# Embedding gather, pairwise dot interactions and three-layer MLP over a batch

A Trainium2 kernel in raw Bass, and a series of changes to it. Each change is traced through the code, then its result is given.

The kernel scores 2048 samples in eight groups of 256, after a prologue that splits seven small tables and the first layer's weights into float32r high and low parts. GpSimd gathers 19 embedding rows per sample by indirect DMA, and PE picks the other seven by matmuls against `onehot`, a ring of three slots that VectorE builds. PE transposes the rows toward `ET`, forms the pairwise products, transposes them by way of `G` and `Z` into `zT_hi` and `zT_lo`, and runs the three layers `L1`, `L2` and `L3`. ScalarE and VectorE empty the eight PSUM banks, and `fill` interleaves the next group's picks and transposes with the current group. Counting semaphores order it all: `bank_full` and `bank_empty` for each bank, with thresholds from `BEFORE` and `PER_GROUP` (for `bank_full`, `FULL_BEFORE` and `FULL_PER_GROUP`), and `onehot_ready`, `onehot_used`, `lo_ready` and others for the buffers.

## The inputs

The reference program's inputs, by name, type and shape:

~~~text
r_dense_features: float32 [2048, 128]
ids: int32 [2048, 26]
tbl_0: float32 [1000, 128]
tbl_1: float32 [1000, 128]
tbl_2: float32 [12500, 128]
tbl_3: float32 [1250, 128]
tbl_4: float32 [125000, 128]
tbl_5: float32 [1250, 128]
tbl_6: float32 [1250, 128]
tbl_7: float32 [1000, 128]
tbl_8: float32 [12500, 128]
tbl_9: float32 [1000, 128]
tbl_10: float32 [12500, 128]
tbl_11: float32 [1000, 128]
tbl_12: float32 [12500, 128]
tbl_13: float32 [1000, 128]
tbl_14: float32 [1000, 128]
tbl_15: float32 [12500, 128]
tbl_16: float32 [1000, 128]
tbl_17: float32 [12500, 128]
tbl_18: float32 [1000, 128]
tbl_19: float32 [1000, 128]
tbl_20: float32 [12500, 128]
tbl_21: float32 [1250, 128]
tbl_22: float32 [12500, 128]
tbl_23: float32 [1000, 128]
tbl_24: float32 [1000, 128]
tbl_25: float32 [1000, 128]
W_top1: float32 [607, 512]
b_top1: float32 [512]
W_top2: float32 [512, 256]
b_top2: float32 [256]
W_top3: float32 [256, 1]
~~~

## The kernel

This version passes the check below.

~~~python
from contextlib import ExitStack
import concourse.bass as bass
from concourse import mybir
F32 = mybir.dt.float32
F32R = mybir.dt.float32r
I32 = mybir.dt.int32
U32 = mybir.dt.uint32
ALU = mybir.AluOpType
ACT = mybir.ActivationFunctionType
P = 128
BATCH = 2048
D = 128
NF = 26
GROUP = 256
NGROUP = BATCH // GROUP
TILES = GROUP // P
NJ, NP = 4, 64
NQ = NP // TILES
SLOTS = NF + 1
ROWS = NJ * SLOTS - 1
VOCAB = [1000, 1000, 12500, 1250, 125000, 1250, 1250, 1000, 12500, 1000, 12500, 1000, 12500,
         1000, 1000, 12500, 1000, 12500, 1000, 1000, 12500, 1250, 12500, 1000, 1000, 1000]
NX = 7
SMALL = 1000
VC = 8
VP = SMALL // VC
PICKED = [f for f in range(NF) if VOCAB[f] == SMALL][:NX]
GATHERED = [f for f in range(NF) if f not in PICKED]
NG = len(GATHERED)
ORDER = GATHERED + PICKED
MAIN = [range(0, 12, 2), range(1, 12, 2)]
REST = [range(12, NF, 2), range(13, NF, 2)]
def runs(slots):
    return sum(NF - s for s in slots)
NMAIN, NREST = [runs(m) for m in MAIN], [runs(r) for r in REST]
CHUNK = [NMAIN[0], NMAIN[1], NP + NREST[1]]
ZCOLS = NMAIN[0] + CHUNK[2]
REST_ROWS = [(0, NP), (NP, CHUNK[2])]
OFF = [runs(MAIN[s % 2][:s // 2]) if s in MAIN[s % 2] else
       NMAIN[0] + NP * (s % 2) + runs(range(REST[s % 2][0], s, 2)) for s in range(NF)]
H1, H2 = 512, 256
M1, M2 = H1 // P, H2 // P
RING = 3
STAGE = 3
HALF = (NX + 1) // 2
TRUNS = [(s, min(4, NG + 1 - s)) for s in range(0, NG + 1, 4)]
TUNITS = [(t, s, n) for t in range(TILES) for s, n in TRUNS]
GUNITS = NP // 4
GTUNITS = [list(range(s, min(s + 8, NF), 2)) for s in range(0, NF, 8)]
PICK_UNITS = [list(range(k, min(k + 2, NX))) for k in range(0, NX, 2)]
FILL = {"G": [0], "L1X": [], "GT": [1, 2], "ZT": [3, 4], "L1": [5], "L2": [6]}
NT = len(TRUNS)
T_FILL = {"L1": range(NT // 2), "L2": range(NT // 2, NT)}
PROLOGUE_T = [range(0), range(0), range(0, 2), range(2, 3), range(3, 4), range(4, NT), range(0)]
LATE = 5
MIDDLE = 2
E0, E1, G0, G1, T0, T1, H0, H1B = range(8)
BANK = {("PICK", u): (E0, E1)[u % 2] for u in range(len(PICK_UNITS))}
BANK |= {("T", u): (T0, T1, G0, G1)[u % 4] for u in range(NT)}
BANK |= {("G", u): (T0, T1, G0, G1)[u % 4] for u in range(GUNITS)}
BANK |= {("T", u): (E0, E1, H0, H1B)[(u - NT) % 4] for u in range(NT, 2 * NT)}
BANK |= {("GT", u): (T0, T1, G0, G1)[u % 4] for u in range(len(GTUNITS))}
BANK |= {("ZT", 0): T0, ("ZT", 1): T1, ("L1", 0): H0, ("L1", 1): H1B, ("L2", 0): H0, ("L2", 1): H1B, ("L3", 0): H0}
USES = list(BANK)
AHEAD = (GUNITS // TILES - 2, GUNITS // TILES - 2)
BEFORE = {use: sum(BANK[o] == BANK[use] for o in USES[:n]) for n, use in enumerate(USES)}
PER_GROUP = [sum(BANK[o] == b for o in USES) for b in range(8)]
FULL_BEFORE = {use: sum(BANK[o] == BANK[use] and o[0] != "PICK" for o in USES[:n]) for n, use in enumerate(USES)}
FULL_PER_GROUP = [sum(BANK[o] == b and o[0] != "PICK" for o in USES) for b in range(8)]
def gram_steps(units):
    steps = []
    for u in units:
        steps += [(v, j) for v, j in ((u, 3), (u - 1, 1), (u, 2), (u - 1, 0)) if v in units]
    return steps + [(units[-1], 1), (units[-1], 0)]
GRAM_STEPS = [gram_steps(range(n)) + gram_steps(range(n, GUNITS)) for n in AHEAD]
def build(nc, dense, idx, rows, gathered_tables, picked_tables, w1p, w1a, w1b, b1, w2, b2, w3,
          ident_in, vid_in, y):
    with ExitStack() as ctx:
        def sb(name, shape, dt=F32):
            return ctx.enter_context(nc.sbuf_tensor(name, shape, dt))
        def sem(name):
            return ctx.enter_context(nc.semaphore(name))
        idx_sb = [sb(f"idx{h}", [P, TILES, NG], U32) for h in (0, 1)]
        dense_sb = [sb(f"dense{h}", [P, TILES, D]) for h in (0, 1)]
        rows_sb = [sb(f"rows{q}", [P, HALF, GROUP], I32) for q in (0, 1)]
        E = sb("E", [P, 2 * TILES, NG, D])
        ET = sb("ET", [P, NP, NJ, SLOTS])
        shared = sb("shared", [P, max(STAGE * VC * D, NF * NP + NJ * ZCOLS)])
        raw = shared[:, 0:STAGE * VC * D].rearrange("p (n m) -> p n m", n=STAGE)
        G = shared[0:ROWS, 0:NF * NP].rearrange("q (f p) -> q f p", p=NP)
        Z = shared[:, NF * NP:NF * NP + NJ * ZCOLS].rearrange("p (j m) -> p j m", j=NJ)
        y_row = sb("y_row", [1, 2, GROUP])
        table_hi = sb("table_hi", [P, NX, VC * D], F32R)
        table_lo = sb("table_lo", [P, NX, VC * D], F32R)
        onehot = sb("onehot", [P, RING, VC, GROUP], F32R)
        zT_hi = sb("zT_hi", [P, len(CHUNK), GROUP], F32R)
        zT_lo = sb("zT_lo", [P, len(CHUNK), GROUP], F32R)
        xT_hi = sb("xT_hi", [P, GROUP], F32R)
        xT_lo = sb("xT_lo", [P, GROUP], F32R)
        h1T = sb("h1T", [P, M1, GROUP])
        h2T = sb("h2T", [P, M2, GROUP])
        ident = sb("ident", [P, P])
        vid = sb("vid", [P, VC])
        w1p_hi = sb("w1p_hi", [P, len(CHUNK), H1], F32R)
        w1p_lo = sb("w1p_lo", [P, len(CHUNK), H1], F32R)
        w1d_hi = sb("w1d_hi", [P, H1], F32R)
        w1d_lo = sb("w1d_lo", [P, H1], F32R)
        w1_raw = E[:, 2 * TILES - 1, :, :].rearrange("p a b -> p (a b)")
        w1p_raw = w1_raw[:, 0:len(CHUNK) * H1].rearrange("p (c m) -> p c m", c=len(CHUNK))
        w1a_raw = w1_raw[:, 3 * H1:4 * H1]
        w1b_raw = h1T[:, 0:2, :].rearrange("p a b -> p (a b)")
        w2_sb = sb("w2_sb", [P, M1, H2])
        w3_sb = sb("w3_sb", [P, M2])
        b1_sb = sb("b1_sb", [P, M1])
        b2_sb = sb("b2_sb", [P, M2])
        bank = [ctx.enter_context(nc.psum_tensor(f"bank_{n}", [P, 512], F32))
                for n in ("E0", "E1", "G0", "G1", "T0", "T1", "H0", "H1")]
        consts_loaded = sem("consts_loaded")
        weights_loaded = sem("weights_loaded")
        w1_loaded = sem("w1_loaded")
        idx_loaded = [sem(f"idx_loaded{h}") for h in (0, 1)]
        dense_loaded = [sem(f"dense_loaded{h}") for h in (0, 1)]
        rows_loaded = [sem(f"rows_loaded{q}") for q in (0, 1)]
        raw_loaded = [sem(f"raw_loaded{n}") for n in range(STAGE)]
        gathered = [[sem(f"gathered{n}_{k}") for k in range(len(TRUNS))] for n in range(2 * TILES)]
        hi_ready = sem("hi_ready")
        lo_ready = sem("lo_ready")
        w1d_sum = sem("w1d_sum")
        w1_hi_ready = sem("w1_hi_ready")
        w1_ready = sem("w1_ready")
        z_hi_ready = sem("z_hi_ready")
        x_lo_ready = sem("x_lo_ready")
        onehot_ready = sem("onehot_ready")
        onehot_used = sem("onehot_used")
        bank_full = [sem(f"bank_full{b}") for b in range(8)]
        bank_empty = [sem(f"bank_empty{b}") for b in range(8)]
        pe_turns = sem("pe_turns")
        pool_turns = sem("pool_turns")
        block_copied = sem("block_copied")
        y_stored = [sem(f"y_stored{h}") for h in (0, 1)]
        block = ctx.enter_context(nc.Block())
        def wait_empty(eng, use, i, h):
            b = BANK[use]
            eng.wait_ge(bank_empty[b], i * (2 * PER_GROUP[b]) + (h * PER_GROUP[b] + BEFORE[use] + 1))
        def wait_copied(eng, uses, i, h):
            for use in {BANK[u]: u for u in uses}.values():
                b = BANK[use]
                eng.wait_ge(bank_empty[b], i * (2 * PER_GROUP[b]) + (h * PER_GROUP[b] + BEFORE[use] + 2))
        def wait_full(eng, use, i, h):
            b = BANK[use]
            n = FULL_PER_GROUP[b]
            eng.wait_ge(bank_full[b], i * (2 * n) + (h * n + FULL_BEFORE[use] + 1))
        def picked(i, h, k):
            return i * (2 * NX) + (h * NX + k + 1)
        def blocks_until(h, step):
            return sum(j > 0 for _, j in GRAM_STEPS[h][:GRAM_STEPS[h].index(step) + 1])
        def zt_main():
            return bank[BANK["ZT", 0]][0:NMAIN[0], :].rearrange("m (j a p) -> m a j p", j=NJ, a=2)
        def zt_rest(a):
            r0, r1 = REST_ROWS[a]
            return bank[BANK["ZT", 1]][r0:r1, :].rearrange("m (j a p) -> m a j p", j=NJ, a=2)[:, a, :, :]
        def group_no(i, h):
            return i * 2 + h
        def et_slots(tile, s, n):
            return ET[:, NQ * tile:NQ * (tile + 1), :, s:s + n].rearrange("d q j f -> d f j q")
        @block.sync
        def _(sync):
            def load_gather_inputs(i, h):
                g = group_no(i, h)
                sync.dma_start(idx_sb[h][:, :, :],
                               idx[bass.ds(g * TILES, TILES), :, :].rearrange("t p f -> p t f")
                               ).then_inc(idx_loaded[h], 16)
                sync.dma_start(dense_sb[h][:, :, :],
                               dense[bass.ds(g * TILES, TILES), :, :].rearrange("t p d -> p t d")
                               ).then_inc(dense_loaded[h], 16)
            def load_rows(i, h, first=False):
                for q in (0, 1):
                    tables = range(q * HALF, min((q + 1) * HALF, NX))
                    if not first:
                        sync.wait_ge(onehot_ready, picked(i, h - 1, tables[-1]))
                    src = rows[:, tables[0]:tables[-1] + 1, bass.ds(group_no(i, h) * GROUP, GROUP)]
                    sync.dma_start(rows_sb[q][:, 0:len(tables), :], src.to_broadcast([P, len(tables), GROUP])
                                   ).then_inc(rows_loaded[q], 16)
            def load_raw(n):
                if n >= STAGE:
                    sync.wait_ge(lo_ready, n - STAGE + 1)
                src = picked_tables[n].rearrange("(p c) d -> p (c d)", c=VC)
                for a, b in ((0, 112), (112, VP)):
                    sync.dma_start(raw[a:b, n % STAGE, :], src[a:b, :]).then_inc(raw_loaded[n % STAGE], 16)
            load_gather_inputs(0, 0)
            load_raw(0)
            load_rows(0, 0, first=True)
            load_raw(1)
            load_raw(2)
            load_gather_inputs(0, 1)
            for n in range(3, NX):
                load_raw(n)
            load_rows(0, 1)
            with sync.Fori(1, NGROUP // 2) as i:
                for h in (0, 1):
                    wait_full(sync, ("T", len(TUNITS) - 1), i - 1, h)
                    load_gather_inputs(i, h)
                    load_rows(i, h)
            for h in (0, 1):
                sync.wait_ge(y_stored[h], NGROUP // 2 * 16 + 1)
        @block.gpsimd
        def _(pool):
            with pool.Fori(0, NGROUP // 2) as i:
                for h in (0, 1):
                    pool.wait_ge(idx_loaded[h], i * 16 + 16)
                    pool.sem_inc(pool_turns, 1)
                    for t in range(TILES):
                        if (h, t) == (1, TILES - 1):
                            pool.wait_ge(w1_ready, 1)
                        for run, (s, n) in enumerate(TRUNS):
                            for table in range(max(s, 1) - 1, s + n - 1):
                                pool.indirect_dma_start(
                                    out=E[:, h * TILES + t, table, :], out_offset=None,
                                    in_=gathered_tables[table],
                                    in_offset=bass.IndirectOffsetOnAxis(ap=idx_sb[h][:, t, table:table + 1], axis=0),
                                ).then_inc(gathered[h * TILES + t][run], 16)
        @block.tensor
        def _(pe):
            def pick(k, i, h, first=False):
                use = ("PICK", k // 2)
                pe.wait_ge(onehot_ready, picked(i, h, k))
                if k % 2 == 0 and not first:
                    wait_empty(pe, use, i, h)
                for c in range(VC):
                    for part in (table_hi, table_lo):
                        last = nc.tensor.matmul(
                            bank[BANK[use]][:, (k % 2) * GROUP:(k % 2 + 1) * GROUP],
                            part[0:VP, k, c * D:(c + 1) * D], onehot[0:VP, k % RING, c, :],
                            start=(c == 0 and part is table_hi), stop=(c == VC - 1 and part is table_lo))
                last.then_inc(onehot_used, 1)
            def fill(stage, i, h, more):
                if more:
                    for k in FILL[stage]:
                        pick(k, i, h + 1)
                    transpose_rows(T_FILL.get(stage, ()), i, h + 1)
            def transpose_rows(units, i, h):
                i, h = (i + 1, 0) if h == 2 else (i, h)
                for u in units:
                    t, s, n = TUNITS[u]
                    if s == 0:
                        pe.wait_ge(dense_loaded[h], i * 16 + 16)
                    tables = n - (s == 0)
                    pe.wait_ge(gathered[h * TILES + t][s // 4], i * (16 * tables) + 16 * tables)
                    wait_empty(pe, ("T", u), i, h)
                    b = BANK["T", u]
                    for k in range(n):
                        src = dense_sb[h][:, t, :] if s + k == 0 else E[:, h * TILES + t, s + k - 1, :]
                        last = nc.tensor.transpose(bank[b][:, k * P:(k + 1) * P], src, ident[:, :])
                    last.then_inc(bank_full[b], 1)
            def gram(units, i, h):
                for u in units:
                    t, first = divmod(u, GUNITS // TILES)
                    if u == 0:
                        wait_copied(pe, [("PICK", n) for n in range(len(PICK_UNITS))], i, h)
                    if first == 0:
                        wait_copied(pe, [("T", n) for n, unit in enumerate(TUNITS) if unit[0] == t], i, h)
                    b = BANK["G", u]
                    wait_empty(pe, ("G", u), i, h)
                    for k in range(4):
                        p = 4 * u + k
                        last = nc.tensor.matmul(
                            bank[b][0:ROWS, k * NJ * NF:(k + 1) * NJ * NF].rearrange("m (j f) -> m j f", j=NJ),
                            ET[:, p, :, :].rearrange("d j s -> d (j s)")[:, 1:], ET[:, p, :, 0:NF],
                            start=True, stop=True)
                    last.then_inc(bank_full[b], 1)
            def l1_out(m):
                return bank[BANK["L1", m // 2]][:, (m % 2) * GROUP:(m % 2 + 1) * GROUP]
            def group(i, h, more=True):
                gram(range(AHEAD[h]), i, h)
                transpose_rows(range(NT, 2 * NT), i, h)
                gram(range(AHEAD[h], GUNITS), i, h)
                fill("G", i, h, more)
                pe.wait_ge(weights_loaded, 16 * 4)
                pe.wait_ge(w1_ready, 1)
                pe.wait_ge(x_lo_ready, i * 2 + (h + 1))
                for u in (0, 1):
                    wait_empty(pe, ("L1", u), i, h)
                    for m in (2 * u, 2 * u + 1):
                        for n, (w, x) in enumerate(((w1d_hi, xT_hi), (w1d_hi, xT_lo), (w1d_lo, xT_hi))):
                            nc.tensor.matmul(l1_out(m), w[:, m * P:(m + 1) * P], x[:, :],
                                             start=(m % 2 == 0 and n == 0), stop=False)
                fill("L1X", i, h, more)
                wait_copied(pe, [("G", u) for u in range(GUNITS)], i, h)
                for u, slots in enumerate(GTUNITS):
                    b = BANK["GT", u]
                    wait_empty(pe, ("GT", u), i, h)
                    pe.sem_inc(pe_turns, 1)
                    for k, s in enumerate(slots):
                        last = nc.tensor.transpose(bank[b][:, k * NJ * SLOTS:k * NJ * SLOTS + ROWS],
                                                   G[:, s:s + 2, :].rearrange("q f p -> q (f p)"),
                                                   ident[0:ROWS, 0:ROWS])
                    last.then_inc(bank_full[b], 1)
                fill("GT", i, h, more)
                wait_copied(pe, [("GT", u) for u in range(len(GTUNITS))], i, h)
                pe.sem_inc(pe_turns, 1)
                for u, (c0, n) in enumerate(((0, NMAIN[0]), (NMAIN[0], CHUNK[2]))):
                    b = BANK["ZT", u]
                    for j in range(NJ):
                        last = nc.tensor.transpose(bank[b][0:n, j * P:(j + 1) * P], Z[:, j, c0:c0 + n], ident[:, :])
                    last.then_inc(bank_full[b], 1)
                fill("ZT", i, h, more)
                pe.wait_ge(z_hi_ready, i * 4 + (2 * h + 1))
                for m in range(M1):
                    cols = slice(m * P, (m + 1) * P)
                    for c, n in enumerate(CHUNK):
                        if (m, c) == (0, 2):
                            pe.wait_ge(z_hi_ready, i * 4 + (2 * h + 2))
                        for w in (w1p_hi, w1p_lo):
                            nc.tensor.matmul(l1_out(m), w[0:n, c, cols], zT_hi[0:n, c, :], start=False, stop=False)
                    if m == 0:
                        wait_copied(pe, [("ZT", 0), ("ZT", 1)], i, h)
                    for c, n in enumerate(CHUNK):
                        last = nc.tensor.matmul(l1_out(m), w1p_hi[0:n, c, cols], zT_lo[0:n, c, :], start=False,
                                                stop=(m % 2 == 1 and c == len(CHUNK) - 1))
                    if m % 2:
                        last.then_inc(bank_full[BANK["L1", m // 2]], 1)
                fill("L1", i, h, more)
                for u in range(M2):
                    b = BANK["L2", u]
                    for c in range(M1):
                        if u == 0 and c % 2 == 0:
                            wait_copied(pe, [("L1", c // 2)], i, h)
                        last = nc.tensor.matmul(bank[b][:, 0:GROUP], w2_sb[:, c, u * P:(u + 1) * P], h1T[:, c, :],
                                                start=(c == 0), stop=(c == M1 - 1))
                    last.then_inc(bank_full[b], 1)
                fill("L2", i, h, more)
                b = BANK["L3", 0]
                for c in range(M2):
                    wait_copied(pe, [("L2", c)], i, h)
                    last = nc.tensor.matmul(bank[b][0:1, 0:GROUP], w3_sb[:, c:c + 1], h2T[:, c, :],
                                            start=(c == 0), stop=(c == M2 - 1))
                last.then_inc(bank_full[b], 1)
            for k in range(NX):
                pe.wait_ge(lo_ready, k + 1)
                pick(k, 0, 0, first=(k // 2 < 2))
                if k == 0:
                    pe.wait_ge(consts_loaded, 16 * 2)
                transpose_rows(PROLOGUE_T[k], 0, 0)
            with pe.Fori(0, NGROUP // 2 - 1) as i:
                group(i, 0)
                group(i, 1)
            group(NGROUP // 2 - 1, 0)
            group(NGROUP // 2 - 1, 1, more=False)
        @block.scalar
        def _(act):
            def copy_rows(units, i, h):
                i, h = (i + 1, 0) if h == 2 else (i, h)
                for u in units:
                    if TUNITS[u][1] // 4 % 2:
                        continue
                    t, s, n = TUNITS[u]
                    b = BANK["T", u]
                    wait_full(act, ("T", u), i, h)
                    if s == 0:
                        nc.scalar.activation(xT_hi[:, :].rearrange("d (j t q) -> d j t q", j=NJ, t=TILES)[:, :, t, :],
                                             bank[b][:, 0:P].rearrange("d (j q) -> d j q", j=NJ), ACT.Copy)
                    nc.scalar.activation(et_slots(t, s, n),
                                         bank[b][:, 0:n * P].rearrange("d (f j q) -> d f j q", f=n, j=NJ),
                                         ACT.Copy).then_inc(bank_empty[b], 1)
            def copy_picked(unit, i, h):
                ks = PICK_UNITS[unit]
                b = BANK["PICK", unit]
                act.wait_ge(onehot_used, picked(i, h, ks[-1]))
                s, n = NG + 1 + ks[0], len(ks)
                nc.scalar.activation(ET[:, :, :, s:s + n].rearrange("d p j f -> d f j p"),
                                     bank[b][:, 0:n * GROUP].rearrange("d (f j p) -> d f j p", f=n, j=NJ),
                                     ACT.Copy).then_inc(bank_empty[b], 1)
            def fill(stage, i, h, more):
                if more:
                    for unit, ks in enumerate(PICK_UNITS):
                        if ks[-1] in FILL[stage]:
                            copy_picked(unit, i, h + 1)
                    copy_rows(T_FILL.get(stage, ()), i, h + 1)
            def copy_gram(units, i, h):
                for u, j in gram_steps(units):
                    b = BANK["G", u]
                    rows = SLOTS * j + NF
                    src = bank[b][0:rows, 0:4 * NJ * NF].rearrange("m (k j f) -> m k j f", k=4, j=NJ)
                    if j == NJ - 1:
                        wait_full(act, ("G", u), i, h)
                    else:
                        act.wait_ge(block_copied, i * (2 * (NJ - 1) * GUNITS)
                                    + (h * (NJ - 1) * GUNITS + blocks_until(h, (u, j + 1))))
                    nc.scalar.activation(G[0:rows, :, 4 * u:4 * u + 4].rearrange("m f k -> m k f"), src[:, :, j, :],
                                         ACT.Copy).then_inc(block_copied if j else bank_empty[b], 1)
            def group(i, h, more=True):
                copy_gram(range(AHEAD[h]), i, h)
                copy_rows(range(NT, 2 * NT), i, h)
                copy_gram(range(AHEAD[h], GUNITS), i, h)
                fill("G", i, h, more)
                fill("L1X", i, h, more)
                for u, slots in enumerate(GTUNITS):
                    b = BANK["GT", u]
                    wait_full(act, ("GT", u), i, h)
                    for k, s in enumerate(slots):
                        for a in (0, 1):
                            src = bank[b][NP * a:NP * (a + 1), k * NJ * SLOTS:(k + 1) * NJ * SLOTS].rearrange(
                                "p (j f) -> p j f", j=NJ)
                            last = nc.scalar.activation(
                                Z[NP * a:NP * (a + 1), :, OFF[s + a]:OFF[s + a] + NF - s - a],
                                src[:, :, s + a:NF], ACT.Copy)
                    last.then_inc(bank_empty[b], 1)
                fill("GT", i, h, more)
                wait_full(act, ("ZT", 0), i, h)
                n = NMAIN[0]
                nc.scalar.activation(zT_hi[0:n, 0:2, :].rearrange("m a (j p) -> m a j p", j=NJ),
                                     zt_main(), ACT.Copy).then_inc(z_hi_ready, 1)
                wait_full(act, ("ZT", 1), i, h)
                for a, (r0, r1) in enumerate(REST_ROWS):
                    last = nc.scalar.activation(zT_hi[r0:r1, 2, :].rearrange("m (j p) -> m j p", j=NJ),
                                                zt_rest(a), ACT.Copy)
                last.then_inc(z_hi_ready, 1)
                fill("ZT", i, h, more)
                b = BANK["L1", 0]
                wait_full(act, ("L1", 0), i, h)
                for m in (0, 1):
                    last = nc.scalar.activation(h1T[:, m, :], bank[b][:, m * GROUP:(m + 1) * GROUP], ACT.Relu,
                                                bias=b1_sb[:, m:m + 1])
                last.then_inc(bank_empty[b], 1)
                fill("L1", i, h, more)
                b = BANK["L2", 0]
                wait_full(act, ("L2", 0), i, h)
                nc.scalar.activation(h2T[:, 0, :], bank[b][:, 0:GROUP], ACT.Relu,
                                     bias=b2_sb[:, 0:1]).then_inc(bank_empty[b], 1)
                fill("L2", i, h, more)
                b = BANK["L3", 0]
                wait_full(act, ("L3", 0), i, h)
                act.wait_ge(y_stored[h], i * 16 + 1)
                nc.scalar.activation(y_row[:, h, :].rearrange("a (t j q) -> a j t q", t=TILES, j=NJ),
                                     bank[b][0:1, 0:GROUP].rearrange("a (j t q) -> a j t q", j=NJ, t=TILES),
                                     ACT.Copy).then_inc(bank_empty[b], 1)
                wait_copied(act, [("L3", 0)], i, h)
                act.dma_start(y[bass.ds(group_no(i, h) * GROUP, GROUP)].rearrange("(a s) -> a s", a=1),
                              y_row[:, h, :]).then_inc(y_stored[h], 16)
            act.dma_start(vid[:, :], vid_in).then_inc(consts_loaded, 16)
            act.dma_start(ident[:, :], ident_in).then_inc(consts_loaded, 16)
            for b in range(8):
                act.sem_inc(bank_empty[b], 1)
            for h in (0, 1):
                act.sem_inc(y_stored[h], 1)
            act.dma_start(b1_sb[:, :], b1).then_inc(weights_loaded, 16)
            act.dma_start(b2_sb[:, :], b2).then_inc(weights_loaded, 16)
            act.dma_start(w3_sb[:, :], w3).then_inc(weights_loaded, 16)
            for n in range(NX):
                act.wait_ge(raw_loaded[n % STAGE], 32 * (n // STAGE + 1))
                nc.scalar.activation(table_hi[0:VP, n, :], raw[0:VP, n % STAGE, :], ACT.Copy).then_inc(hi_ready, 1)
                if n == 1:
                    act.dma_start(w1p_raw[:, :, :], w1p.rearrange("(c p) m -> p c m", p=P)).then_inc(w1_loaded, 16)
                    act.dma_start(w1a_raw, w1a).then_inc(w1_loaded, 16)
                    act.dma_start(w1b_raw, w1b).then_inc(w1_loaded, 16)
                    act.dma_start(w2_sb[:, :, :], w2.rearrange("(c p) m -> p c m", p=P)).then_inc(weights_loaded, 16)
                if n == NX - 2:
                    act.wait_ge(w1_loaded, 16 * 3)
                    nc.scalar.activation(w1p_hi[:, :, :], w1p_raw[:, :, :], ACT.Copy).then_inc(w1_hi_ready, 1)
                for unit, ks in enumerate(PICK_UNITS):
                    if ks[-1] == n - 1:
                        copy_picked(unit, 0, 0)
                if n > 0:
                    copy_rows(PROLOGUE_T[n - 1], 0, 0)
            copy_picked(len(PICK_UNITS) - 1, 0, 0)
            copy_rows(PROLOGUE_T[NX - 1], 0, 0)
            act.wait_ge(w1d_sum, 1)
            nc.scalar.activation(w1d_hi[:, :], w1a_raw, ACT.Copy).then_inc(w1_hi_ready, 1)
            with act.Fori(0, NGROUP // 2 - 1) as i:
                group(i, 0)
                group(i, 1)
            group(NGROUP // 2 - 1, 0)
            group(NGROUP // 2 - 1, 1, more=False)
        @block.vector
        def _(dve):
            def make_onehot(k, i, h, first=False):
                q = k // HALF
                if k % HALF == 0:
                    dve.wait_ge(rows_loaded[q], i * 32 + 16 * (h + 1))
                if k >= RING:
                    dve.wait_ge(onehot_used, picked(i, h, k - RING))
                elif not first:
                    dve.wait_ge(onehot_used, picked(i, h - 1, k + RING if k + RING < NX else k))
                for c in range(VC):
                    last = nc.vector.tensor_scalar(onehot[0:VP, k % RING, c, :], rows_sb[q][0:VP, k % HALF, :],
                                                   vid[0:VP, c:c + 1], None, op0=ALU.is_equal)
                last.then_inc(onehot_ready, 1)
            def copy_rows(units, i, h):
                i, h = (i + 1, 0) if h == 2 else (i, h)
                for u in units:
                    if TUNITS[u][1] // 4 % 2 == 0:
                        continue
                    t, s, n = TUNITS[u]
                    b = BANK["T", u]
                    wait_full(dve, ("T", u), i, h)
                    nc.vector.tensor_copy(et_slots(t, s, n),
                                          bank[b][:, 0:n * P].rearrange("d (f j q) -> d f j q", f=n, j=NJ)
                                          ).then_inc(bank_empty[b], 1)
            def group(i, h, more=True):
                if more:
                    for k in range(MIDDLE):
                        make_onehot(k, i, h + 1)
                copy_rows(range(NT, 2 * NT), i, h)
                wait_copied(dve, [("T", u) for u, (_, s, _) in enumerate(TUNITS) if s == 0], i, h)
                nc.vector.tensor_tensor(xT_lo[:, :].rearrange("d (j p) -> d j p", j=NJ),
                                        ET[:, :, :, 0].rearrange("d p j -> d j p"),
                                        xT_hi[:, :].bitcast(F32).rearrange("d (j p) -> d j p", j=NJ),
                                        op=ALU.subtract).then_inc(x_lo_ready, 1)
                if more:
                    for k in range(MIDDLE, LATE):
                        make_onehot(k, i, h + 1)
                dve.wait_ge(z_hi_ready, i * 4 + (2 * h + 1))
                n = NMAIN[0]
                nc.vector.tensor_tensor(zT_lo[0:n, 0:2, :].rearrange("m a (j p) -> m a j p", j=NJ), zt_main(),
                                        zT_hi[0:n, 0:2, :].bitcast(F32).rearrange("m a (j p) -> m a j p", j=NJ),
                                        op=ALU.subtract).then_inc(bank_empty[BANK["ZT", 0]], 1)
                dve.wait_ge(z_hi_ready, i * 4 + (2 * h + 2))
                for a, (r0, r1) in enumerate(REST_ROWS):
                    last = nc.vector.tensor_tensor(zT_lo[r0:r1, 2, :].rearrange("m (j p) -> m j p", j=NJ), zt_rest(a),
                                                   zT_hi[r0:r1, 2, :].bitcast(F32).rearrange("m (j p) -> m j p", j=NJ),
                                                   op=ALU.subtract)
                last.then_inc(bank_empty[BANK["ZT", 1]], 1)
                if more:
                    for k in range(LATE, NX):
                        make_onehot(k, i, h + 1)
                b = BANK["L1", 1]
                wait_full(dve, ("L1", 1), i, h)
                for m in (2, 3):
                    last = nc.vector.tensor_scalar(h1T[:, m, :], bank[b][:, (m - 2) * GROUP:(m - 1) * GROUP],
                                                   b1_sb[:, m:m + 1], 0.0, op0=ALU.add, op1=ALU.max)
                last.then_inc(bank_empty[b], 1)
                if more:
                    copy_rows(T_FILL["L1"], i, h + 1)
                b = BANK["L2", 1]
                wait_full(dve, ("L2", 1), i, h)
                nc.vector.tensor_scalar(h2T[:, 1, :], bank[b][:, 0:GROUP], b2_sb[:, 1:2], 0.0,
                                        op0=ALU.add, op1=ALU.max).then_inc(bank_empty[b], 1)
                if more:
                    copy_rows(T_FILL["L2"], i, h + 1)
            dve.wait_ge(consts_loaded, 32)
            for n in range(NX):
                make_onehot(n, 0, 0, first=True)
                dve.wait_ge(hi_ready, n + 1)
                nc.vector.tensor_tensor(table_lo[0:VP, n, :], raw[0:VP, n % STAGE, :],
                                        table_hi[0:VP, n, :].bitcast(F32), op=ALU.subtract).then_inc(lo_ready, 1)
                if n > 0:
                    copy_rows(PROLOGUE_T[n - 1], 0, 0)
            copy_rows(PROLOGUE_T[NX - 1], 0, 0)
            dve.wait_ge(w1_loaded, 16 * 3)
            nc.vector.tensor_tensor(w1a_raw, w1a_raw, w1b_raw, op=ALU.add).then_inc(w1d_sum, 1)
            dve.wait_ge(lo_ready, NX)
            nc.vector.memset(Z[:, :, :], 0.0)
            dve.wait_ge(w1_hi_ready, 1)
            nc.vector.tensor_tensor(w1p_lo[:, :, :], w1p_raw[:, :, :], w1p_hi[:, :, :].bitcast(F32), op=ALU.subtract)
            dve.wait_ge(w1_hi_ready, 2)
            nc.vector.tensor_tensor(w1d_lo[:, :], w1a_raw, w1d_hi[:, :].bitcast(F32),
                                    op=ALU.subtract).then_inc(w1_ready, 1)
            with dve.Fori(0, NGROUP // 2 - 1) as i:
                group(i, 0)
                group(i, 1)
            group(NGROUP // 2 - 1, 0)
            group(NGROUP // 2 - 1, 1, more=False)
def _pair_row(a, b):
    f, g = min(a, b), max(a, b)
    return D + NF + f * (2 * NF - f - 1) // 2 + g - f - 1
def kernel(**inputs):
    import numpy as np
    import concourse.bacc as bacc
    from concourse.bass_utils import run_bass_kernel_spmd
    ids = np.ascontiguousarray(inputs["ids"])
    w1 = np.ascontiguousarray(inputs["W_top1"])
    w1p = np.zeros((len(CHUNK) * P, H1), w1.dtype)
    for a in range(NF):
        pairs = [D + ORDER[b] if a == 0 else _pair_row(ORDER[a - 1], ORDER[b]) for b in range(a, NF)]
        if a in MAIN[a % 2]:
            first = P * (a % 2) + OFF[a]
        else:
            first = 2 * P + OFF[a] - NMAIN[0]
        w1p[first:first + len(pairs)] = w1[pairs]
    vid = (VC * np.arange(P)[:, None] + np.arange(VC)[None, :]).astype(np.float32)
    host = {
        "dense": np.ascontiguousarray(inputs["r_dense_features"]).reshape(BATCH // P, P, D),
        "idx": np.ascontiguousarray(ids[:, GATHERED]).reshape(BATCH // P, P, NG),
        "rows": np.ascontiguousarray(ids[:, PICKED].T.reshape(NX, NGROUP, TILES, NJ, NQ).transpose(0, 1, 3, 2, 4)
                                     ).reshape(1, NX, BATCH),
        "w1p": w1p,
        "w1a": np.ascontiguousarray(w1[:D]),
        "w1b": np.ascontiguousarray(w1[-D:]),
        "b1": np.ascontiguousarray(np.asarray(inputs["b_top1"]).reshape(M1, P).T),
        "w2": np.ascontiguousarray(inputs["W_top2"]),
        "b2": np.ascontiguousarray(np.asarray(inputs["b_top2"]).reshape(M2, P).T),
        "w3": np.ascontiguousarray(np.asarray(inputs["W_top3"]).reshape(M2, P).T),
        "ident": np.eye(P, dtype=np.float32),
        "vid": vid,
    }
    for f in range(NF):
        host[f"tbl_{f}"] = np.ascontiguousarray(inputs[f"tbl_{f}"])
    nc = bacc.Bacc("TRN2", target_bir_lowering=False, num_devices=1)
    ap = {k: nc.dram_tensor(f"in_{k}", a.shape, mybir.dt.from_np(a.dtype), kind="ExternalInput").ap()
          for k, a in host.items()}
    y = nc.dram_tensor("y", (BATCH,), F32, kind="ExternalOutput").ap()
    build(nc, ap["dense"], ap["idx"].bitcast(U32), ap["rows"],
          [ap[f"tbl_{f}"] for f in GATHERED], [ap[f"tbl_{f}"] for f in PICKED],
          ap["w1p"], ap["w1a"], ap["w1b"], ap["b1"], ap["w2"], ap["b2"], ap["w3"], ap["ident"], ap["vid"], y)
    r = run_bass_kernel_spmd(nc, [{f"in_{k}": a for k, a in host.items()}], core_ids=[0])
    return r.results[0]["y"].reshape(BATCH, 1)
~~~

## The check

Each version is built for the chip and then run in the instruction-level simulator with its race detector on. The run must end, and the outputs must be finite and agree with the reference within bounds. A version can fail by a data race (a PSUM bank conflict among them), a semaphore race, a deadlock, NaN or inf, wrong values, a read of memory that it has not written, or a refusal by the build. The simulator fills memory that was never written with NaN and refuses most reads of bytes that still belong to an earlier tile.

## Change 1, to the kernel above

This one passes the check and is taken as given; a later change starts from it.

~~~diff
--- before.py
+++ after.py
@@ -137,6 +137,8 @@
         pe_turns = sem("pe_turns")
         pool_turns = sem("pool_turns")
         block_copied = sem("block_copied")
+        h2_first = sem("h2_first")
+        h2_weighted = sem("h2_weighted")
         y_stored = [sem(f"y_stored{h}") for h in (0, 1)]
         block = ctx.enter_context(nc.Block())
         def wait_empty(eng, use, i, h):
@@ -159,6 +161,19 @@
         def zt_rest(a):
             r0, r1 = REST_ROWS[a]
             return bank[BANK["ZT", 1]][r0:r1, :].rearrange("m (j a p) -> m a j p", j=NJ, a=2)[:, a, :, :]
+        def dot_units(engine, more):
+            return [u for u in range(len(GTUNITS)) if (0 if more else u % 2) == engine]
+        def copy_dots(eng, copy, units, i, h):
+            for u in units:
+                b = BANK["GT", u]
+                wait_full(eng, ("GT", u), i, h)
+                for k, s in enumerate(GTUNITS[u]):
+                    for a in (0, 1):
+                        src = bank[b][NP * a:NP * (a + 1), k * NJ * SLOTS:(k + 1) * NJ * SLOTS].rearrange(
+                            "p (j f) -> p j f", j=NJ)
+                        last = copy(Z[NP * a:NP * (a + 1), :, OFF[s + a]:OFF[s + a] + NF - s - a],
+                                    src[:, :, s + a:NF])
+                last.then_inc(bank_empty[b], 1)
         def group_no(i, h):
             return i * 2 + h
         def et_slots(tile, s, n):
~~~

## Change 2, on top of change 1

~~~diff
--- before.py
+++ after.py
@@ -99,6 +99,7 @@
         xT_lo = sb("xT_lo", [P, GROUP], F32R)
         h1T = sb("h1T", [P, M1, GROUP])
         h2T = sb("h2T", [P, M2, GROUP])
+        ones = sb("ones", [P, 1])
         ident = sb("ident", [P, P])
         vid = sb("vid", [P, VC])
         w1p_hi = sb("w1p_hi", [P, len(CHUNK), H1], F32R)
@@ -250,9 +251,9 @@
                 last.then_inc(onehot_used, 1)
             def fill(stage, i, h, more):
                 if more:
+                    transpose_rows(T_FILL.get(stage, ()), i, h + 1)
                     for k in FILL[stage]:
                         pick(k, i, h + 1)
-                    transpose_rows(T_FILL.get(stage, ()), i, h + 1)
             def transpose_rows(units, i, h):
                 i, h = (i + 1, 0) if h == 2 else (i, h)
                 for u in units:
@@ -270,12 +271,12 @@
             def gram(units, i, h):
                 for u in units:
                     t, first = divmod(u, GUNITS // TILES)
-                    if u == 0:
-                        wait_copied(pe, [("PICK", n) for n in range(len(PICK_UNITS))], i, h)
                     if first == 0:
                         wait_copied(pe, [("T", n) for n, unit in enumerate(TUNITS) if unit[0] == t], i, h)
                     b = BANK["G", u]
                     wait_empty(pe, ("G", u), i, h)
+                    if u == 0:
+                        wait_copied(pe, [("PICK", n) for n in range(len(PICK_UNITS))], i, h)
                     for k in range(4):
                         p = 4 * u + k
                         last = nc.tensor.matmul(
@@ -344,12 +345,10 @@
                                                 start=(c == 0), stop=(c == M1 - 1))
                     last.then_inc(bank_full[b], 1)
                 fill("L2", i, h, more)
+                pe.wait_ge(h2_weighted, i * 2 + (h + 1))
                 b = BANK["L3", 0]
-                for c in range(M2):
-                    wait_copied(pe, [("L2", c)], i, h)
-                    last = nc.tensor.matmul(bank[b][0:1, 0:GROUP], w3_sb[:, c:c + 1], h2T[:, c, :],
-                                            start=(c == 0), stop=(c == M2 - 1))
-                last.then_inc(bank_full[b], 1)
+                nc.tensor.matmul(bank[b][0:1, 0:GROUP], ones[:, :], h2T[:, 1, :], start=True, stop=True
+                                 ).then_inc(bank_full[b], 1)
             for k in range(NX):
                 pe.wait_ge(lo_ready, k + 1)
                 pick(k, 0, 0, first=(k // 2 < 2))
@@ -387,10 +386,10 @@
                                      ACT.Copy).then_inc(bank_empty[b], 1)
             def fill(stage, i, h, more):
                 if more:
+                    copy_rows(T_FILL.get(stage, ()), i, h + 1)
                     for unit, ks in enumerate(PICK_UNITS):
                         if ks[-1] in FILL[stage]:
                             copy_picked(unit, i, h + 1)
-                    copy_rows(T_FILL.get(stage, ()), i, h + 1)
             def copy_gram(units, i, h):
                 for u, j in gram_steps(units):
                     b = BANK["G", u]
@@ -409,17 +408,7 @@
                 copy_gram(range(AHEAD[h], GUNITS), i, h)
                 fill("G", i, h, more)
                 fill("L1X", i, h, more)
-                for u, slots in enumerate(GTUNITS):
-                    b = BANK["GT", u]
-                    wait_full(act, ("GT", u), i, h)
-                    for k, s in enumerate(slots):
-                        for a in (0, 1):
-                            src = bank[b][NP * a:NP * (a + 1), k * NJ * SLOTS:(k + 1) * NJ * SLOTS].rearrange(
-                                "p (j f) -> p j f", j=NJ)
-                            last = nc.scalar.activation(
-                                Z[NP * a:NP * (a + 1), :, OFF[s + a]:OFF[s + a] + NF - s - a],
-                                src[:, :, s + a:NF], ACT.Copy)
-                    last.then_inc(bank_empty[b], 1)
+                copy_dots(act, lambda out, in_: nc.scalar.activation(out, in_, ACT.Copy), dot_units(0, more), i, h)
                 fill("GT", i, h, more)
                 wait_full(act, ("ZT", 0), i, h)
                 n = NMAIN[0]
@@ -495,7 +484,7 @@
                 if k >= RING:
                     dve.wait_ge(onehot_used, picked(i, h, k - RING))
                 elif not first:
-                    dve.wait_ge(onehot_used, picked(i, h - 1, k + RING if k + RING < NX else k))
+                    dve.wait_ge(onehot_used, picked(i, h - 1, range(k, NX, RING)[-1]))
                 for c in range(VC):
                     last = nc.vector.tensor_scalar(onehot[0:VP, k % RING, c, :], rows_sb[q][0:VP, k % HALF, :],
                                                    vid[0:VP, c:c + 1], None, op0=ALU.is_equal)
@@ -524,6 +513,7 @@
                 if more:
                     for k in range(MIDDLE, LATE):
                         make_onehot(k, i, h + 1)
+                copy_dots(dve, nc.vector.tensor_copy, dot_units(1, more), i, h)
                 dve.wait_ge(z_hi_ready, i * 4 + (2 * h + 1))
                 n = NMAIN[0]
                 nc.vector.tensor_tensor(zT_lo[0:n, 0:2, :].rearrange("m a (j p) -> m a j p", j=NJ), zt_main(),
@@ -546,12 +536,20 @@
                 last.then_inc(bank_empty[b], 1)
                 if more:
                     copy_rows(T_FILL["L1"], i, h + 1)
+                wait_copied(dve, [("L2", 0)], i, h)
+                nc.vector.tensor_scalar(h2T[:, 0, :], h2T[:, 0, :], w3_sb[:, 0:1], None, op0=ALU.mult
+                                        ).then_inc(h2_first, 1)
                 b = BANK["L2", 1]
                 wait_full(dve, ("L2", 1), i, h)
                 nc.vector.tensor_scalar(h2T[:, 1, :], bank[b][:, 0:GROUP], b2_sb[:, 1:2], 0.0,
                                         op0=ALU.add, op1=ALU.max).then_inc(bank_empty[b], 1)
+                dve.wait_ge(h2_first, i * 2 + (h + 1))
+                wait_copied(dve, [("L2", 1)], i, h)
+                nc.vector.scalar_tensor_tensor(h2T[:, 1, :], h2T[:, 1, :], w3_sb[:, 1:2], h2T[:, 0, :],
+                                               op0=ALU.mult, op1=ALU.add).then_inc(h2_weighted, 1)
                 if more:
                     copy_rows(T_FILL["L2"], i, h + 1)
+            nc.vector.memset(ones[:, :], 1.0)
             dve.wait_ge(consts_loaded, 32)
             for n in range(NX):
                 make_onehot(n, 0, 0, first=True)
~~~

The change reorders `fill`, shares the last group's `GT` copies between ScalarE and VectorE, applies `w3_sb` on VectorE before a `ones` matmul, and alters the `onehot` wait. Two things are to be checked: whether `make_onehot` refills a slot only after the last pick that reads it, and whether each `GT` unit is copied into `Z` by exactly one engine for both values of `more`.

`RING` is 3, so slot 0 of `onehot` serves tables 0, 3 and 6, slot 1 serves 1 and 4, and slot 2 serves 2 and 5. `range(k, NX, RING)[-1]` is therefore 6, 4 or 5, and each `pick` raises `onehot_used` once, on its last matmul. For `k >= RING` the wait names pick `k - RING`, the slot's previous reader. Each refill follows its last reader even with pick 6 after the transposes. PE reaches pick 6 before its wait on `h2_weighted`, so no circle forms.

`dot_units(0, True)` lists all four units and `dot_units(1, True)` none. With `more=False` ScalarE takes 0 and 2, in banks T0 and G0, and VectorE takes 1 and 3, in T1 and G1. Each unit raises `bank_empty` once, as PE's wait for `GT` counts.

`h2_first` and the two `L2` waits order the in-place updates of `h2T`. The last update raises `h2_weighted`, for which PE's matmul against `ones` waits. The moved `PICK` wait in `gram` still precedes every matmul of unit 0.

Verdict: it passes the check.

Result: the version passed the check.

## Change 3, to the kernel above

~~~diff
--- before.py
+++ after.py
@@ -548,7 +548,6 @@
             copy_rows(PROLOGUE_T[NX - 1], 0, 0)
             dve.wait_ge(w1_loaded, 16 * 3)
             nc.vector.tensor_tensor(w1a_raw, w1a_raw, w1b_raw, op=ALU.add).then_inc(w1d_sum, 1)
-            dve.wait_ge(lo_ready, NX)
             nc.vector.memset(Z[:, :, :], 0.0)
             dve.wait_ge(w1_hi_ready, 1)
             nc.vector.tensor_tensor(w1p_lo[:, :, :], w1p_raw[:, :, :], w1p_hi[:, :, :].bitcast(F32), op=ALU.subtract)
~~~

The change removes VectorE's wait on `lo_ready` that stood before the memset of `Z`. Two things are to be checked: whether VectorE's own reads of `raw` for `table_lo` are ordered before the memset of the overlapping bytes of `shared`, and whether the DMA writes of `raw` and ScalarE's reads of it for `table_hi` are finished before that memset by the waits that remain.

`Z` starts at column `NF * NP` = 1664 of `shared` and holds `NJ * ZCOLS` = 956 columns, up to 2619. A `raw` stage is 1024 columns, so `Z` overlaps stage 1 (1024 to 2047) and stage 2 (2048 to 3071). VectorE's last reads there are for table 4 in stage 1 and table 5 in stage 2. Of the remaining waits, the one that reaches furthest is VectorE's copy of `T` unit 3, which PE transposed after `pe.wait_ge(lo_ready, k + 1)` with `k` = 4. That covers tables 0 to 4. No wait covers the subtraction for table 5, which raises `lo_ready` to 6, so the memset of `Z` is unordered against that read of `shared`.

VectorE waits for `hi_ready` 7, so all seven ScalarE reads are finished, and each followed its full `raw_loaded` count. This place holds.

On a chip eleven VectorE instructions stand between the read and the memset in a strict FIFO queue, but the check asks for a wait between them even so.

Verdict: it fails with a data race.

Result: the version failed with a data race.

~~~text
RaceCondition: Single-core race (core 0)
WRITE(shared) without proper synchronization with prior op READ(shared) which is DVE instruction #55, but this WRITE is only synchronized with DVE instructions through #46.
Prior Instruction I-3379 : DVE TensorTensor wait:S[hi_ready]>=6 out=[dt.float32r@table_lo_set+5120:[[7168, 125], [1, 1024]]] in=[dt.float32@shared_set+2048:[[3072, 125], [1, 1024]], dt.float32@table_hi_set+5120:[[7168, 125], [1, 1024]]] op=AluOpType.subtract  update:S[lo_ready]++1
Current Instruction I-3395 : DVE Memset out=[dt.float32@shared_set+1664:[[3072, 128], [1, 956]]] mode=Const constant=0 
~~~

## Change 4, to the kernel above

~~~diff
--- before.py
+++ after.py
@@ -99,6 +99,7 @@
         xT_lo = sb("xT_lo", [P, GROUP], F32R)
         h1T = sb("h1T", [P, M1, GROUP])
         h2T = sb("h2T", [P, M2, GROUP])
+        ones = sb("ones", [P, 1])
         ident = sb("ident", [P, P])
         vid = sb("vid", [P, VC])
         w1p_hi = sb("w1p_hi", [P, len(CHUNK), H1], F32R)
@@ -137,6 +138,8 @@
         pe_turns = sem("pe_turns")
         pool_turns = sem("pool_turns")
         block_copied = sem("block_copied")
+        h2_first = sem("h2_first")
+        h2_weighted = sem("h2_weighted")
         y_stored = [sem(f"y_stored{h}") for h in (0, 1)]
         block = ctx.enter_context(nc.Block())
         def wait_empty(eng, use, i, h):
@@ -329,12 +332,10 @@
                                                 start=(c == 0), stop=(c == M1 - 1))
                     last.then_inc(bank_full[b], 1)
                 fill("L2", i, h, more)
+                pe.wait_ge(h2_weighted, i * 2 + (h + 1))
                 b = BANK["L3", 0]
-                for c in range(M2):
-                    wait_copied(pe, [("L2", c)], i, h)
-                    last = nc.tensor.matmul(bank[b][0:1, 0:GROUP], w3_sb[:, c:c + 1], h2T[:, c, :],
-                                            start=(c == 0), stop=(c == M2 - 1))
-                last.then_inc(bank_full[b], 1)
+                nc.tensor.matmul(bank[b][0:1, 0:GROUP], ones[:, :], h2T[:, 1, :], start=True, stop=True
+                                 ).then_inc(bank_full[b], 1)
             for k in range(NX):
                 pe.wait_ge(lo_ready, k + 1)
                 pick(k, 0, 0, first=(k // 2 < 2))
@@ -531,12 +532,20 @@
                 last.then_inc(bank_empty[b], 1)
                 if more:
                     copy_rows(T_FILL["L1"], i, h + 1)
+                wait_copied(dve, [("L2", 0)], i, h)
+                nc.vector.tensor_scalar(h2T[:, 0, :], h2T[:, 0, :], w3_sb[:, 0:1], None, op0=ALU.mult
+                                        ).then_inc(h2_first, 1)
                 b = BANK["L2", 1]
                 wait_full(dve, ("L2", 1), i, h)
                 nc.vector.tensor_scalar(h2T[:, 1, :], bank[b][:, 0:GROUP], b2_sb[:, 1:2], 0.0,
                                         op0=ALU.add, op1=ALU.max).then_inc(bank_empty[b], 1)
+                dve.wait_ge(h2_first, i * 2 + (h + 1))
+                wait_copied(dve, [("L2", 1)], i, h)
+                nc.vector.scalar_tensor_tensor(h2T[:, 1, :], h2T[:, 1, :], w3_sb[:, 1:2], h2T[:, 0, :],
+                                               op0=ALU.mult, op1=ALU.add).then_inc(h2_weighted, 1)
                 if more:
                     copy_rows(T_FILL["L2"], i, h + 1)
+            nc.vector.memset(ones[:, :], 1.0)
             dve.wait_ge(consts_loaded, 32)
             for n in range(NX):
                 make_onehot(n, 0, 0, first=True)
~~~

The change multiplies `h2T` by `w3_sb` and sums its halves on VectorE, then reduces over partitions with one matmul against `ones`. Two things are to be checked: whether `h2_first` and the `L2` waits order each in-place update of `h2T` after the write it reads, and whether PE's single wait on `h2_weighted` covers `h2T`, `ones` and the release of the `L3` bank without a circular wait.

`wait_copied(dve, [("L2", 0)], i, h)` needs `bank_empty` of `H0` at 8i + 4h + 4: the initial one, then ScalarE's copies of `T` unit 7, `L1` 0 and `L2` 0. The first multiply thus reads a finished `h2T[:, 0, :]`. It raises `h2_first` once per group, and the ReLU into `h2T[:, 1, :]` raises `bank_empty` of `H1B`. `scalar_tensor_tensor` waits for both. The Trainium skill's page "VectorE: DVE Perf Modes" says the drain alone does not make a same-engine read after write safe; these waits do.

`h2_weighted` rises once per group, on that last update, and PE waits for `i * 2 + (h + 1)`. The memset of `ones` heads VectorE's FIFO queue, so it is covered. VectorE has by then seen `L2` 0 copied out of `H0`, so `L3` may overwrite that bank. PE issues both `L2` units and `fill("L2")` before its wait, and VectorE's updates need nothing later from PE, so no circle closes. Later writes to `h2T` follow the next `L2`, behind this matmul.

Verdict: it passes the check.

Result: the version passed the check.

## Change 5, on top of change 2

~~~diff
--- before.py
+++ after.py
@@ -484,7 +484,7 @@
                 if k >= RING:
                     dve.wait_ge(onehot_used, picked(i, h, k - RING))
                 elif not first:
-                    dve.wait_ge(onehot_used, picked(i, h - 1, range(k, NX, RING)[-1]))
+                    dve.wait_ge(onehot_used, picked(i, h - 1, k + RING if k + RING < NX else k))
                 for c in range(VC):
                     last = nc.vector.tensor_scalar(onehot[0:VP, k % RING, c, :], rows_sb[q][0:VP, k % HALF, :],
                                                    vid[0:VP, c:c + 1], None, op0=ALU.is_equal)
@@ -513,7 +513,6 @@
                 if more:
                     for k in range(MIDDLE, LATE):
                         make_onehot(k, i, h + 1)
-                copy_dots(dve, nc.vector.tensor_copy, dot_units(1, more), i, h)
                 dve.wait_ge(z_hi_ready, i * 4 + (2 * h + 1))
                 n = NMAIN[0]
                 nc.vector.tensor_tensor(zT_lo[0:n, 0:2, :].rearrange("m a (j p) -> m a j p", j=NJ), zt_main(),
~~~

The change restores the earlier `onehot_used` count in `make_onehot` and removes VectorE's call of `copy_dots`. Two things are to be checked: whether the pick that last reads an `onehot` slot is finished before VectorE refills it, given the order inside `fill`, and whether every `GT` unit of the last group is copied into `Z` and its `bank_empty` raised by some engine.

Slot 0 of `onehot` serves tables 0, 3 and 6. For `k` = 0 the restored expression `k + RING if k + RING < NX else k` gives 3, so the refill waits for pick 3. In `fill("L2")` PE runs `transpose_rows` for units 2, 3 and 4 first and pick 6 after them. VectorE's latest news from PE is then `T` unit 3, filled before pick 6.

The first group's pick 6 is covered, because `dve.wait_ge(w1_hi_ready, 2)` follows ScalarE's copy of that pick. At the start of the second group VectorE refills slot 0 for the third group once `onehot_used` is 11, while the second group's pick 6 raises it to 14. That pick's matmuls can still be reading the slot of `onehot` that VectorE writes.

`dot_units(0, False)` is `[0, 2]`, so in the last group nobody copies units 1 and 3. `bank_empty` of T1 stays at 55 where PE waits for 56, a deadlock. It lies in the eighth group, so the race in the second is met first.

Verdict: it fails with a data race.

Result: the version failed with a data race.

~~~text
RaceCondition: Single-core race (core 0)
WRITE(onehot) without proper synchronization with prior op READ(onehot) which is PE instruction #411, but this WRITE is only synchronized with PE instructions through #405.
Prior Instruction I-1043 :  PE Matmult out=[dt.float32@bank_E1_set:[[512, 128], [1, 256]]] in=[dt.float32r@onehot_set:[[6144, 125], [1, 256]], dt.float32r@table_lo_set+6144:[[7168, 125], [1, 128]]] start_tensor_calc=False stop_tensor_calc=False tile_size=(128, 128) tile_position=(0, 0) 
[cut]
~~~
